# A change to a kernel

A Trainium2 kernel in raw Bass. Each change is traced through the code before it is run; then its result is given, and at the end why.

## The inputs

From the reference program:

~~~python
kernel_name = 'mk_conv_attn_hybrid_d2_conv_nchw128_bec5f7'
~~~

The reference program's inputs, by name, type and shape:

~~~text
x: float32 [32, 128, 32, 32]
L0_conv_weight: float32 [128, 128, 3, 3]
L0_conv_bias: float32 [128]
L1_attn_rx_theta: float32 [8]
L1_attn_ry_theta: float32 [8]
L1_attn_w_comb: float32 [128, 128]
L1_attn_b_comb: float32 [128]
L1_attn_w1: float32 [512, 8]
L1_attn_b1: float32 [512]
L1_attn_w2: float32 [128, 512]
L1_attn_b2: float32 [128]
L1_attn_g1: float32 [128]
L1_attn_beta1: float32 [128]
L1_attn_g2: float32 [128]
L1_attn_beta2: float32 [128]
L1_ffn_router_w: float32 [128, 8]
L1_ffn_router_b: float32 [8]
L1_ffn_expert_w: float32 [8, 128, 128]
L1_ffn_expert_b: float32 [8, 128]
~~~

## The kernel

This version passes the check below. Parts that the changes do not touch are left out, as marked.

~~~python
import math
from contextlib import ExitStack
import numpy as np
import concourse.bass as bass
from concourse import mybir
F32 = mybir.dt.float32
F16 = mybir.dt.float16
BF16 = mybir.dt.bfloat16
I32 = mybir.dt.int32
ALU = mybir.AluOpType
ACT = mybir.ActivationFunctionType
AX = mybir.AxisListType
IMAGES, C, SIDE, TOKENS = 32, 128, 32, 1024
PADDED = SIDE + 2
GROUP_CHANNELS = 4
BLOCKS = TOKENS // 128
HALF = TOKENS // 2
HEADS, D = 16, 8
QUADS = HEADS // 4
FEATURES, HIDDEN, CHUNKS = 8, 512, 4
# ... lines 21 to 27 left out
SPLIT = 1024.0
SCORE_SCALE = 1.0 / (math.sqrt(D) * SPLIT * SPLIT)
DATA_SCALE = 512.0
WEIGHT_SCALE = 2.0 ** 14
TINY = 1e-30
EXPONENT_BITS = 0x7F800000
PAIR_PRODUCTS = ((0, 0), (0, 1), (1, 0))
ROUND = 1.5 * 2.0 ** 23
TURN_HI = 6.28125
TURN_LO = 2.0 * math.pi - 6.28125
HALF_SINE = (0.7071067781556869, -0.029462767169504807, 0.00036827228376790403,
             -2.1886103953064436e-06, 7.195782692868076e-09)
EPS = 1e-5
# ... lines 41 to 84 stand in the diff
        return tuple(OFFSET)
    return tuple(stage for stage, ahead in OFFSET.items() if 0 <= step + ahead < IMAGES)
def before(step, count):
    if isinstance(step, int):
        return sum(count(stages_of(s)) for s in range(FIRST, step))
    each = count(tuple(OFFSET))
    return step * each + (before(STEADY_FIRST, count) - STEADY_FIRST * each)
def conv_hybrid(nc, x, conv_w, conv_b, group_mean, identity, theta, ry, w_comb, b_comb, w1, b1, w2, b2,
                g1, beta1, g2, beta2, router_w, router_b, expert_w, expert_b, earlier, out):
    ctx = ExitStack()
    with ctx:
        def sb(name, shape, dtype=F32):
            return ctx.enter_context(nc.sbuf_tensor(name, shape, dtype))
# ... lines 98 to 110 left out
        bias_hidden = sb("bias_hidden", [128, CHUNKS])
        w_project = sb("w_project", [128, CHUNKS, C])
# ... lines 113 to 130 left out
        image = sb("image", [C, TOKENS])
# ... lines 132 to 137 left out
        tokens = [sb(f"tokens_of{n}", [128, BLOCKS, C]) for n in range(UNROLL)]
        normed = [sb(f"normed_of{n}", [128, BLOCKS, C]) for n in range(UNROLL)]
# ... lines 140 to 144 left out
        key_rows, query_rows = ([nc.dram_tensor(f"{name}_rows{n}", (2 * 128, TOKENS), F16, kind="Internal").ap()
                                 for n in range(2)] for name in ("key", "query"))
        keys = sb("keys", [128, QUADS, TOKENS], F16)
# ... lines 148 to 154 left out
        context = sb("context", [128, BLOCKS, C])
# ... lines 156 to 167 left out
        hidden = sb("hidden", [128, CHUNKS, HALF])
        gated = hidden[:].rearrange("p (n j) t -> p n j t", n=2)
# ... lines 170 to 175 left out
        x2 = sb("x2", [128, BLOCKS, C])
        normed3, normed3_t = context, context_t
# ... lines 178 to 191 left out
        mixed = x2
# ... lines 193 to 199 left out
        bank = ctx.enter_context(nc.psum_tensor("bank", [128, HALF], F32))
# ... lines 201 to 206 left out
        job_ready = sem("job_ready")
        job_taken = sem("job_taken")
# ... lines 209 to 212 left out
        keys_moved = [sem(f"keys{n}_moved") for n in range(2)]
# ... lines 214 to 224 left out
        normed2_ready, x2_ready = sem("normed2_ready"), sem("x2_ready")
        feature_ready = sem("feature_ready")
        normed3_ready, normed3_split = sem("normed3_ready"), sem("normed3_split")
# ... lines 228 to 233 left out
        loads = [(raw_conv, conv_w), (bias_conv, conv_b.rearrange("c one -> one c").broadcast_to([128, C])),
                 (mean_of_group, group_mean), (ident, identity),
                 (shift, theta), (ry_angle[:, 0, :], ry), (w_combine, w_comb), (bias_combine, b_comb),
                 (w_hidden_rest[:, 0, :], w1), (bias_hidden, b1), (w_project, w2), (bias_project, b2), (gain1, g1),
                 (offset1, beta1), (gain2, g2), (offset2, beta2), (w_router, router_w),
                 (bias_router, router_b), (raw_expert, expert_w), (bias_expert, expert_b),
                 (is_earlier, earlier)]
        FILLS = 10
        MOVES = 4
        def everywhere(row):
            return row[:, :].unsqueeze(1).broadcast_to([128, BLOCKS // 2, row.shape[1]])
        def blocks_of(half):
            return slice(4 * half, 4 * half + 4)
# ... lines 247 to 253 stand in the diff
                engine.wait_ge(semaphore, value)
        def steps(engine, body):
            for step in range(FIRST, STEADY_FIRST):
                body(step, step % UNROLL)
            with engine.Fori(STEADY_FIRST, STEADY_END - UNROLL + 1, UNROLL) as first:
                for n in range(UNROLL):
                    body(first + n, (STEADY_FIRST + n) % UNROLL)
            for step in range(STEADY_END, LAST + 1):
                body(step, step % UNROLL)
        block = ctx.enter_context(nc.Block())
        @block.sync
        def _(sp):
            for tile, source in loads:
                sp.dma_start(tile if isinstance(tile, bass.AP) else tile[:], source).then_inc(weights_loaded, 16)
            sp.wait_ge(w_hidden_split, 1)
            for pairing in range(PARTS * PARTS):
                sp.dma_start(w_hidden[FEATURES * pairing:FEATURES * (pairing + 1), :],
                             w_hidden_part[:, pairing % PARTS, :]).then_inc(w_hidden_stacked, 16)
            def spill_keys(which):
                for n in range(2):
                    sp.dma_start(key_rows[which].rearrange("(h n s) t -> n h s t", n=2, s=2 * D)[n],
                                 turned[:, which, :]).then_inc(spill_done[which], 16)
                    sp.dma_start(query_rows[which].rearrange("(h n d) t -> n h d t", n=2, d=D)[n],
                                 turned[:, which, :]).then_inc(spill_done[which], 16)
            def move_keys(which):
                for q in range(2):
                    quad = 2 * which + q
                    for tile, rows_of in ((keys, key_rows[which]), (queries, query_rows[which])):
                        sp.dma_start(tile[:, quad, :],
                                     rows_of.rearrange("(n q s) t -> q n s t", q=2, s=STRIP)[q]) \
                            .then_inc(keys_moved[which], 16)
            def step_program(step, phase):
                stages = stages_of(step)
                jobs, base, where = job_counter(step)
                if "tail" in stages:
                    sp.wait_ge(job_taken, base + where["image", 1, 0] + 1)
                    sp.dma_start(out[step + OFFSET["tail"], :, :], image_out[:]).then_inc(image_stored, 16)
                if "attend" in stages:
                    if "tail" not in stages:
                        wait(sp, scores_ready, step * PAIRS)
                    sp.wait_ge(spill_done[1], 16 * MOVES * step + 16 * MOVES)
# ... lines 295 to 301 stand in the diff
                    for which in range(2):
                        sp.wait_ge(job_taken, base + where["key", which, 0] + 1)
                        spill_keys(which)
                    sp.wait_ge(spill_done[0], 16 * MOVES * at + 16 * MOVES)
                    move_keys(0)
            steps(sp, step_program)
            sp.wait_ge(image_stored, 16 * IMAGES)
        @block.tensor
        def _(pe):
            pe.wait_ge(weights_loaded, 16 * len(loads))
            pe.wait_ge(filled, FILLS)
            pe.wait_ge(w_hidden_stacked, 16 * PARTS * PARTS)
            pe.wait_ge(peaks_ready, 1)
# ... lines 315 to 322 left out
            def score_group(image_at, phase, group):
                quad, half, blk = where_is(group)
# ... lines 325 to 327 left out
                for head in range(4):
                    rows = slice(STRIP * head, STRIP * (head + 1))
                    pair = 2 * phase + 2 * group + head // 2
                    last = nc.tensor.matmul(scores[pair % 3][:, head % 2 * HALF:(head % 2 + 1) * HALF],
                                            keys[rows, quad, 128 * blk:128 * (blk + 1)],
                                            queries[rows, quad, half * HALF:(half + 1) * HALF],
# ... lines 334 to 336 left out
            def sum_group(image_at, phase, group, scored):
                quad, half, blk = where_is(group)
                unit = group // 16
                if group % 32 == 0:
                    pe.wait_ge(values_ready[group // 32], image_at + 1)
                if group % 16 == 0:
                    wait(pe, sums_saved, image_at * QUADS + unit)
                if not scored:
                    pe.wait_ge(probs_ready, image_at * PAIRS + (2 * group + 2))
                for head in range(4):
                    pair = 2 * phase + 2 * group + head // 2
                    last = nc.tensor.matmul(sums_acc[STRIP * head:STRIP * (head + 1), :],
                                            values[:, blk, 8 * (quad // 2) + 2 * head + quad % 2, :],
                                            probs[:, pair % RING, head % 2 * HALF:(head % 2 + 1) * HALF],
                                            start=(group % 16 == 0), stop=(group % 16 == 15))
                if group % 16 == 15:
                    last.then_inc(sums_ready, 1)
# ... lines 354 to 360 stand in the diff
                    last = nc.tensor.matmul(to[:, 0:1], mean_of_group[:], channel_stats[:, 0:1], start=True, stop=True)
                elif kind == "spread":
                    pe.wait_ge(deviation_ready, at + 1)
                    last = nc.tensor.matmul(to[:, 0:1], mean_of_group[:], group_stats[:, 2:3], start=True, stop=True)
# ... lines 365 to 371 stand in the diff
                                                padded[:, of_data, row:row + SIDE // 2, tap % 3:tap % 3 + SIDE],
                                                start=(n == 0), stop=(n == 26))
                elif kind in ("tokens", "turn_context", "turn_tokens", "image"):
                    if kind == "turn_tokens":
                        pe.wait_ge(normed3_ready, 2 * at + i + 1)
                    elif kind == "image":
                        pe.wait_ge(mixed_ready, BLOCKS * at + 4 * i + 4)
                    source = {"turn_context": context, "turn_tokens": normed3, "image": mixed}
                    for n in range(4):
                        blk = 4 * i + n
                        piece = layer0[:, 128 * blk:128 * (blk + 1)] if kind == "tokens" else source[kind][:, blk, :]
                        last = nc.tensor.transpose(to[:, 128 * n:128 * (n + 1)], piece, ident[:])
                elif kind == "key":
# ... lines 385 to 390 left out
                elif kind == "context":
# ... lines 392 to 397 left out
                elif kind == "combine":
# ... lines 399 to 402 left out
                elif kind == "features":
# ... lines 404 to 408 left out
                elif kind == "turn_gates":
                    pe.wait_ge(gates_ready, at + 1)
                    last = nc.tensor.transpose(to[:, 0:128], gates_wide[:].rearrange("p z a e -> p (z a e)"), ident[:])
                elif kind == "hidden":
                    last = nc.tensor.matmul(to[:, :], w_hidden[:, 128 * j:128 * (j + 1)],
                                            feature_t[:, i * HALF:(i + 1) * HALF], start=True, stop=True)
                elif kind == "project":
                    for m in range(PROJECT_PARTS[j], PROJECT_PARTS[j + 1]):
                        n, chunk = m // CHUNKS, m % CHUNKS
                        last = nc.tensor.matmul(to[:, 128 * n:128 * (n + 1)], hidden[:, chunk, 128 * n:128 * (n + 1)],
                                                w_project[:, chunk, :],
                                                start=(chunk == 0), stop=(chunk == CHUNKS - 1))
                elif kind == "route":
                    for blk in range(BLOCKS):
                        last = nc.tensor.matmul(to[:, EXPERTS * blk:EXPERTS * (blk + 1)],
                                                normed3_t[:, 128 * blk:128 * (blk + 1)],
                                                w_router[:], start=True, stop=True)
                elif kind == "expert_bias":
                    last = nc.tensor.matmul(to[:, :], gates_t[:],
                                            bias_expert[:, 4 * i:4 * i + 4, :].rearrange("p a c -> p (a c)"),
                                            start=True, stop=True)
                elif kind == "expert":
                    if i % 4 == 0 and j == 0:
                        pe.wait_ge(normed3_split, 2 * at + (i // 4 + 1))
                    for of_data, of_weight in PAIR_PRODUCTS:
# ... lines 434 to 440 stand in the diff
                jobs, base, where = job_counter(step)
                for group in range(GROUPS):
                    scored = False
                    if group + 2 < GROUPS:
                        if "attend" in stages:
                            score_group(step, phase, group + 2)
                            scored = True
# ... lines 448 to 460 stand in the diff
        def _(act):
            GATE_GROUP = 42
            def step_program(step, phase):
                stages = stages_of(step)
                for pair in range(PAIRS):
                    if pair == 2 * GATE_GROUP and "finish" in stages:
                        act.wait_ge(below_ready, step + OFFSET["finish"] + 1)
                        nc.scalar.activation(weight[:], below[:], ACT.Exp).then_inc(weight_ready, 1)
                    if "attend" in stages:
                        act.wait_ge(scores_ready, step * PAIRS + (pair + 1))
                        at = 2 * phase + pair
                        nc.scalar.activation(probs[:, at % RING, :], scores[at % 3][:, :], ACT.Exp,
                                             scale=SCORE_SCALE).then_inc(probs_ready, 1)
            steps(act, step_program)
        @block.gpsimd
        def _(pool):
# ... lines 477 to 487 left out
            def layer_rstd(layer, at, half):
                blocks = blocks_of(half)
                pool.wait_ge(stats_ready[layer], 2 * at + (half + 1))
# ... lines 491 to 494 left out
            def scale_x1(at, half):
                part = normed1[:, blocks_of(half), :]
                pool.wait_ge(normed1_ready, 2 * at + (half + 1))
                nc.gpsimd.tensor_tensor(part, part, everywhere(gain1), ALU.mult).then_inc(x1_scaled, 1)
                pool.wait_ge(x1_scaled, 2 * at + (half + 1))
                nc.gpsimd.tensor_tensor(x1_bias[:, blocks_of(half), :], part, everywhere(offset1_bias),
                                        ALU.add).then_inc(x1_bias_ready, 1)
            def add_x2(at, phase, half):
                part = normed2[:, blocks_of(half), :]
                pool.wait_ge(normed2_ready, 2 * at + (half + 1))
                link(nc.gpsimd.tensor_tensor(part, part, everywhere(gain2), ALU.mult))
                nc.gpsimd.tensor_tensor(x2[:, blocks_of(half), :], part, tokens[phase][:, blocks_of(half), :],
                                        ALU.add).then_inc(x2_ready, 1)
            def mix(base, where, blk):
                pool.wait_ge(job_taken, base + (where["expert", blk, 1] + 1))
# ... lines 510 to 514 left out
                                        ALU.add).then_inc(mixed_ready, 1)
            def make_angle(at, phase, half):
                blocks = blocks_of(half)
                pool.wait_ge(normed_ready, 2 * at + (half + 1))
                nc.gpsimd.tensor_tensor(angle[:, blocks, :], normed[phase][:, blocks, :], everywhere(shift),
                                        ALU.add).then_inc(angle_ready, 1)
            def bias_residuals(at, phase, half):
                blocks = blocks_of(half)
                pool.wait_ge(angle_ready, 2 * at + (half + 1))
                nc.gpsimd.tensor_tensor(normed[phase][:, blocks, :], normed[phase][:, blocks, :],
                                        everywhere(bias_combine), ALU.add).then_inc(normed_biased, 1)
                link(nc.gpsimd.tensor_tensor(tokens[phase][:, blocks, :], tokens[phase][:, blocks, :],
                                             everywhere(offset2), ALU.add))
            def step_program(step, phase):
# ... lines 529 to 541 stand in the diff
                    layer_rstd(3, finish, 0)
                    add_x2(finish, finish_phase, 1)
                    layer_rstd(3, finish, 1)
                if "pre" in stages:
                    pool.wait_ge(job_taken, base + (where["spread", 0, 0] + 1))
                    link(nc.gpsimd.tensor_tensor(group_rstd[:, 0:1], group_stats[:, 3:4], eps[:, 0:1], ALU.add))
                    nc.gpsimd.tensor_tensor(group_rstd[:, 1:2], group_rstd[:, 0:1], minus_half[:, 0:1],
                                            ALU.pow).then_inc(group_rstd_ready, 1)
                if "conv" in stages:
                    layer_rstd(0, conv, 0)
                    layer_rstd(0, conv, 1)
                    make_angle(conv, conv_phase, 0)
                    make_angle(conv, conv_phase, 1)
                if "finish" in stages:
# ... lines 556 to 564 stand in the diff
                    layer_rstd(1, step, 0)
                if "finish" in stages:
                    mix(base, where, 4)
                if "attend" in stages:
                    scale_x1(step, 0)
                if "finish" in stages:
                    mix(base, where, 5)
                    mix(base, where, 6)
                pool.sem_clear(pool_step)
            steps(pool, step_program)
        @block.vector
        def _(dve):
            done = [0]
# ... lines 578 to 595 left out
            def split(whole, parts, rest):
                link(nc.vector.tensor_copy(parts[0], whole))
                link(nc.vector.tensor_tensor(rest, whole, parts[0], ALU.subtract))
                link(nc.vector.tensor_copy(parts[1], rest))
                link(nc.vector.tensor_tensor(rest, rest, parts[1], ALU.subtract))
                return nc.vector.tensor_copy(parts[2], rest)
# ... lines 602 to 617 left out
            for n, raw in enumerate((raw_conv, raw_expert)):
# ... lines 619 to 633 left out
            for n, (raw, parts) in enumerate(((raw_conv, w_conv[:].rearrange("p v t c -> p v (t c)")),
                                              (raw_expert, w_expert[:]))):
                link(nc.vector.tensor_scalar(parts[:, 0, :], raw, weight_scale[:, n:n + 1], None, ALU.mult))
                nc.vector.scalar_tensor_tensor(parts[:, 1, :], raw, weight_scale[:, n:n + 1], parts[:, 0, :],
# ... lines 638 to 641 left out
            def channel_moments(at):
                dve.wait_ge(image_loaded, 16 * at + 16)
                nc.vector.bn_stats(pixel_stats[:, 0, :], image[:, 0:HALF])
                link(nc.vector.bn_stats(pixel_stats[:, 1, :], image[:, HALF:TOKENS]))
                nc.vector.bn_aggr(channel_stats[:], pixel_stats[:].rearrange("p a s -> p (a s)")).then_inc(moments_ready, 1)
            def normalise_image(at, part):
                by_row = layer0[:].rearrange("p (r c) -> p r c", c=SIDE)
                high, low = (padded[:, n, 1:SIDE + 1, 1:SIDE + 1] for n in range(2))
                if part == 0:
                    dve.wait_ge(group_rstd_ready, at + 1)
                    link(nc.vector.tensor_scalar(layer0[:], image[:], group_stats[:, 0:1], group_rstd[:, 1:2],
                                                 ALU.subtract, ALU.mult))
                elif part == 1:
                    link(nc.vector.tensor_scalar(high, by_row, DATA_SCALE, None, ALU.mult))
                else:
                    nc.vector.scalar_tensor_tensor(low, by_row, DATA_SCALE, high, ALU.mult,
                                                   ALU.subtract).then_inc(padded_ready, 1)
            def token_moments(layer, source, blocks, ends_half):
                for blk in blocks:
                    last = nc.vector.bn_stats(block_stats[:, layer, blk, :], source[:, blk, :])
                link(last)
                for blk in blocks:
                    last = nc.vector.bn_aggr(token_stats[:, layer, blk, :], block_stats[:, layer, blk, :])
                if ends_half:
                    last.then_inc(stats_ready[layer], 1)
            def normalise(layer, at, half, source, target):
                dve.wait_ge(rstd_ready[layer], 2 * at + (half + 1))
                for blk in range(4 * half, 4 * half + 4):
                    last = nc.vector.tensor_scalar(target[:, blk, :], source[:, blk, :], token_stats[:, layer, blk, 0:1],
                                                   rstd[:, layer, blk:blk + 1], ALU.subtract, ALU.mult)
                return last
# ... lines 673 to 689 left out
            def cosine_part(part, at):
                w, square, to = angle, turns, cosine
                if part == 0:
                    dve.wait_ge(angle_ready, 2 * at + 2)
                    link(nc.vector.tensor_scalar(turns, w, 1.0 / (2.0 * math.pi), ROUND, ALU.mult, ALU.add))
                elif part == 1:
                    link(nc.vector.tensor_scalar(turns, turns, ROUND, None, ALU.subtract))
                elif part == 2:
                    link(nc.vector.scalar_tensor_tensor(w, turns, -TURN_HI, w, ALU.mult, ALU.add))
                elif part == 3:
                    link(nc.vector.scalar_tensor_tensor(w, turns, -TURN_LO, w, ALU.mult, ALU.add))
                elif part == 4:
                    link(nc.vector.tensor_tensor(square, w, w, ALU.mult))
                elif part == 5:
                    link(nc.vector.tensor_scalar(to, square, HALF_SINE[4], None, ALU.mult))
                elif part < 9:
                    link(nc.vector.scalar_tensor_tensor(to, to, HALF_SINE[9 - part], square, ALU.add, ALU.mult))
                elif part == 9:
                    link(nc.vector.scalar_tensor_tensor(w, to, HALF_SINE[0], w, ALU.add, ALU.mult))
                elif part == 10:
                    link(nc.vector.tensor_tensor(square, w, w, ALU.mult))
                else:
                    link(nc.vector.tensor_scalar(to, square, -1.0, 1.0, ALU.mult, ALU.add))
            def cosine_products(first, end):
                by_head = scratch[:, 2, :].rearrange("p (h d) -> p h d", d=D)
                cos = [by_head[:, :, d] for d in range(D)]
                for d in range(first, end):
                    if d == 1:
                        nc.vector.tensor_tensor(product[:, :, 0], cos[1], cos[2], ALU.mult)
                        link(nc.vector.tensor_tensor(product[:, :, 1], cos[0], cos[1], ALU.mult))
                    else:
                        if d + 1 < D:
                            nc.vector.tensor_tensor(product[:, :, 0], product[:, :, 0], cos[d + 1], ALU.mult)
                        link(nc.vector.tensor_tensor(product[:, :, d], product[:, :, d - 1], cos[d], ALU.mult))
            def split_products(part):
                if part == 0:
# ... lines 726 to 739 left out
            def rank_experts(part):
                other, own = (logits[:].unsqueeze(2).broadcast_to(all_pairs),
                              logits[:].unsqueeze(3).broadcast_to(all_pairs))
                if part == 0:
                    link(nc.vector.tensor_reduce(top[:], logits[:], axis=AX.X, op=ALU.max))
                    nc.vector.tensor_tensor(below[:], logits[:], top[:].unsqueeze(2).broadcast_to(gate_shape),
                                            ALU.subtract).then_inc(below_ready, 1)
                    link(nc.vector.tensor_tensor(tied[:], other, own, ALU.is_equal))
                elif part == 1:
                    nc.vector.tensor_tensor(ahead_of[:], other, own, ALU.is_gt)
                    link(nc.vector.tensor_tensor(tied[:], tied[:], is_earlier[:].unsqueeze(1).broadcast_to(all_pairs),
                                                 ALU.mult))
                else:
                    link(nc.vector.tensor_tensor(ahead_of[:], ahead_of[:], tied[:], ALU.add))
                    link(nc.vector.tensor_reduce(rank[:], ahead_of[:], axis=AX.X, op=ALU.add))
            def weigh_experts(at):
                dve.wait_ge(weight_ready, at + 1)
                link(nc.vector.scalar_tensor_tensor(chosen[:], rank[:], float(CHOSEN), weight[:], ALU.is_lt, ALU.mult))
                link(nc.vector.tensor_reduce(chosen_sum[:], chosen[:], axis=AX.X, op=ALU.add))
                link(nc.vector.reciprocal(chosen_inv[:], chosen_sum[:]))
                nc.vector.tensor_tensor(gates, chosen[:], chosen_inv[:].unsqueeze(2).broadcast_to(gate_shape),
                                        ALU.mult).then_inc(gates_ready, 1)
# ... lines 762 to 764 left out
            def split_normed3(half):
                columns = slice(half * HALF, (half + 1) * HALF)
                high, low = (normed3_halves[:, n, columns] for n in range(2))
                link(nc.vector.tensor_scalar(high, normed3_t[:, columns], DATA_SCALE, None, ALU.mult))
                nc.vector.scalar_tensor_tensor(low, normed3_t[:, columns], DATA_SCALE, high, ALU.mult,
                                               ALU.subtract).then_inc(normed3_split, 1)
            def save_sums(at, unit):
                which, half = unit // 2, unit % 2
                dve.wait_ge(sums_ready, QUADS * at + (unit + 1))
                nc.vector.tensor_copy(sums[:, which, half * HALF:(half + 1) * HALF],
                                      sums_acc[:, :]).then_inc(sums_saved, 1)
            def take(step, phase, base, stage, kind, i, j, number):
                at = step + OFFSET[stage]
                kept = (phase + OFFSET[stage]) % UNROLL
# ... lines 779 to 782 left out
                def taken(instruction):
                    instruction.then_inc(job_taken, 1)
                def before_that(semaphore, value):
                    wait(dve, semaphore, value)
                if kind == "key":
                    before_that(spill_done[i], 16 * MOVES * at)
                elif kind == "image" and i == 0:
                    before_that(image_stored, 16 * at)
                elif kind == "combine" and i == 0:
                    before_that(normed_biased, 2 * at + 2)
                elif kind == "project":
                    before_that(x1_bias_ready, 2 * at + (i + 1))
                elif kind == "expert" and j == 0:
                    before_that(mixed_ready, BLOCKS * at + (i - 1))
                dve.wait_ge(job_ready, base + (number + 1))
                if kind == "mean":
                    taken(nc.vector.tensor_copy(group_stats[:, 0:1], frm[:, 0:1]))
                    dve.wait_ge(job_taken, base + (number + 1))
# ... lines 801 to 804 left out
                elif kind == "spread":
                    taken(nc.vector.tensor_copy(group_stats[:, 3:4], frm[:, 0:1]))
                elif kind == "conv":
                    taken(nc.vector.scalar_tensor_tensor(layer0[:, columns], frm[:, :], unscale[:, 0:1],
                                                         image[:, columns], ALU.mult, ALU.add))
                elif kind == "tokens":
                    taken(nc.vector.tensor_tensor(tokens[kept][:, blocks, :], by_token, everywhere(bias_conv), ALU.add))
                elif kind == "key":
                    taken(nc.vector.tensor_copy(turned[:, i, :], frm[:, :].bitcast(F16)))
                elif kind == "context":
# ... lines 815 to 818 left out
                    taken(nc.vector.tensor_tensor(
                        context[:, 2 * i:2 * i + 2, :].rearrange("p a (h q d) -> p (a h) q d", q=2, d=D),
                        by_pair[:, :, 0:2 * (D + 1)].rearrange("p h (q e) -> p h q e", q=2)[:, :, :, 0:D],
                        inverse.unsqueeze(3).broadcast_to([128, 16, 2, D]), ALU.mult))
                elif kind == "turn_context":
                    taken(nc.vector.tensor_copy(context_t[:, columns], frm[:, :]))
                elif kind == "combine":
                    taken(nc.vector.tensor_tensor(attended[:, blocks, :], by_token, normed[kept][:, blocks, :], ALU.add))
                elif kind == "features":
                    taken(nc.vector.tensor_copy(feature_t[:], frm[0:STACK, :].bitcast(BF16)))
                elif kind == "hidden":
                    taken(nc.vector.tensor_scalar(hidden[:, j, :], frm[:, :], bias_hidden[:, j:j + 1], 0.0,
                                                  ALU.add, ALU.max))
                elif kind == "project":
                    taken(nc.vector.tensor_tensor(projected[:, blocks, :], by_token, x1_bias[:, blocks, :], ALU.add))
                elif kind == "turn_tokens":
                    taken(nc.vector.tensor_copy(normed3_t[:, columns], frm[:, :]))
                elif kind == "route":
# ... lines 837 to 839 left out
                elif kind == "turn_gates":
                    taken(nc.vector.tensor_copy(gates_t[:], frm[0:BLOCKS * EXPERTS, 0:128]))
                elif kind == "expert_bias":
                    taken(nc.vector.tensor_tensor(mixed[:, blocks, :], by_token, x2[:, blocks, :], ALU.add))
                elif kind == "expert":
                    taken(nc.vector.tensor_tensor(
                        gated[:, i % 2, j, :].rearrange("p (a c) -> p a c", a=4), by_token,
                        gates_unscaled[:, i, 4 * j:4 * j + 4].unsqueeze(2).broadcast_to([128, 4, C]), ALU.mult))
                elif kind == "image":
                    taken(nc.vector.tensor_copy(image_out[:, columns], frm[:, :]))
            def step_program(step, phase):
                stages = stages_of(step)
                jobs, base, where = job_counter(step)
                done[0] = 0
                pre, conv, keyed, finish = (step + OFFSET[stage] for stage in ("pre", "conv", "keys", "finish"))
                kept = (phase + OFFSET["conv"]) % UNROLL
# ... lines 856 to 864 stand in the diff
                        if group == 56:
                            made("combine", 0, 1)
                            token_moments(1, attended, range(0, 4), True)
                        if group == 58:
                            normalise(1, step, 0, attended, normed1).then_inc(normed1_ready, 1)
                    if "finish" in stages:
                        if group == 6:
                            made("combine", 1, 1)
                            token_moments(1, attended, range(4, 8), True)
                        if group == 8:
                            normalise(1, finish, 1, attended, normed1).then_inc(normed1_ready, 1)
                        if group == 10:
                            feature_cosines(finish)
                        if group == 11:
                            stack_features()
                        if group == 20:
                            made("project", 0, 2)
                            token_moments(2, projected, range(0, 2), False)
                        if group == 21:
# ... lines 884 to 961 stand in the diff
def kernel(x, L0_conv_weight, L0_conv_bias, L1_attn_rx_theta, L1_attn_ry_theta, L1_attn_w_comb, L1_attn_b_comb,
           L1_attn_w1, L1_attn_b1, L1_attn_w2, L1_attn_b2, L1_attn_g1, L1_attn_beta1, L1_attn_g2, L1_attn_beta2,
           L1_ffn_router_w, L1_ffn_router_b, L1_ffn_expert_w, L1_ffn_expert_b):
    import concourse.bacc as bacc
    from concourse.bass_utils import run_bass_kernel_spmd
    def rows(row, times=1):
        return np.tile(np.asarray(row)[None, :], (128, times))
    bias_blocks = np.zeros((BLOCKS, EXPERTS, BLOCKS, C), np.float32)
    for blk in range(BLOCKS):
        bias_blocks[blk, :, blk, :] = np.asarray(L1_ffn_expert_b)
    laid_out = {
        "x": np.asarray(x).reshape(IMAGES, C, TOKENS),
        "conv_w": np.asarray(L0_conv_weight).transpose(1, 2, 3, 0).reshape(C, 9 * C),
# ... lines 975 to 983 left out
        "b1": np.asarray(L1_attn_b1).reshape(CHUNKS, 128).T,
        "w2": np.asarray(L1_attn_w2).reshape(C, CHUNKS, 128).transpose(2, 1, 0),
# ... lines 986 to 994 left out
        "earlier": np.tile(np.tril(np.ones((EXPERTS, EXPERTS), np.float32), -1)[None], (128, 1, 1)),
# ... lines 996 to 998 left out
    for name, array in laid_out.items():
        array = np.ascontiguousarray(array)
        arrays[f"in_{name}"] = array
        args.append(nc.dram_tensor(f"in_{name}", array.shape, mybir.dt.from_np(array.dtype), kind="ExternalInput").ap())
# ... lines 1003 to 1006 left out
~~~

## The check

Each version is built for the chip and then run in the instruction-level simulator with its race detector on. The run must end, and the outputs must be finite and agree with the reference within bounds. A version can fail by a data race, a semaphore race, a deadlock, NaN or inf, wrong values, a read of memory that it has not written, or a refusal by the build. The simulator fills memory that was never written with NaN and refuses most reads of bytes that still belong to an earlier tile.

## Change 1, to the kernel above

~~~diff
--- before.py
+++ after.py
@@ -41,44 +41,43 @@
 FIRST, LAST = -3, IMAGES + 1
 OFFSET = {"pre": 3, "conv": 2, "keys": 1, "attend": 0, "finish": -1, "tail": -2}
 STEADY_FIRST, STEADY_END, UNROLL = 2, IMAGES - 3, 3
-MID, END = 0, 1
 def schedule():
-    jobs = [(0, END, "tail", "expert", 7, 1)]
-    jobs += [(1 + n, END, "finish", "context", 2 + n, 0) for n in range(2)]
-    jobs += [(3, END, "finish", "turn_context", 1, 0)]
-    jobs += [(4 + n, END, "finish", "combine", 1, n) for n in range(2)]
-    jobs += [(6 + n, END, "conv", "conv", 0, n) for n in range(5)]
-    jobs += [(11, END, "tail", "image", 1, 0)]
-    jobs += [(12, END, "finish", "features", 0, 0)]
-    jobs += [(13 + 7 * i + j, END, "finish", "hidden", i, j) for i in range(2) for j in range(CHUNKS)]
-    jobs += [(17 + 7 * i + n, END, "finish", "project", i, n) for i in range(2) for n in range(3)]
-    jobs += [(27 + n, END, "conv", "conv", 1, n) for n in range(5)]
-    jobs += [(32 + 3 * i, END, "finish", "turn_tokens", i, 0) for i in range(2)]
-    jobs += [(33 + i, END, "conv", "tokens", i, 0) for i in range(2)]
-    jobs += [(36, END, "finish", "route", 0, 0)]
-    jobs += [(37 + i, END, "keys", "key", i, 0) for i in range(2)]
-    jobs += [(39, MID, "pre", "mean", 0, 0), (40, MID, "pre", "spread", 0, 0)]
-    jobs += [(40, END, "finish", "turn_gates", 0, 0)]
-    jobs += [(41 + i, END, "finish", "expert_bias", i, 0) for i in range(2)]
-    jobs += [(at, END, "finish", "expert", n // 2, n % 2)
-             for n, at in enumerate((43, 44, 45, 46, 47, 48, 49, 53, 57, 58, 59, 60, 61, 62, 63))]
-    jobs += [(50 + n, END, "attend", "context", n, 0) for n in range(2)]
-    jobs += [(52, END, "attend", "turn_context", 0, 0)]
-    jobs += [(54 + n, END, "attend", "combine", 0, n) for n in range(2)]
-    jobs += [(56, END, "finish", "image", 0, 0)]
-    return sorted(jobs, key=lambda job: job[0:2])
+    jobs = [(0, "tail", "expert", 7, 1)]
+    jobs += [(1 + n, "finish", "context", 2 + n, 0) for n in range(2)]
+    jobs += [(3, "finish", "turn_context", 1, 0)]
+    jobs += [(4 + n, "finish", "combine", 1, n) for n in range(2)]
+    jobs += [(6 + n, "conv", "conv", 0, n) for n in range(5)]
+    jobs += [(11, "tail", "image", 1, 0)]
+    jobs += [(12, "finish", "features", 0, 0)]
+    jobs += [(13 + 7 * i + j, "finish", "hidden", i, j) for i in range(2) for j in range(CHUNKS)]
+    jobs += [(17 + 7 * i + n, "finish", "project", i, n) for i in range(2) for n in range(3)]
+    jobs += [(27 + n, "conv", "conv", 1, n) for n in range(4)]
+    jobs += [(31 + 3 * i, "finish", "turn_tokens", i, 0) for i in range(2)]
+    jobs += [(32 + i, "conv", "tokens", i, 0) for i in range(2)]
+    jobs += [(35, "finish", "route", 0, 0)]
+    jobs += [(36 + i, "keys", "key", i, 0) for i in range(2)]
+    jobs += [(38, "pre", "mean", 0, 0), (39, "pre", "spread", 0, 0)]
+    jobs += [(40, "finish", "turn_gates", 0, 0)]
+    jobs += [(41 + i, "finish", "expert_bias", i, 0) for i in range(2)]
+    jobs += [(at, "finish", "expert", n // 2, n % 2)
+             for n, at in enumerate((43, 44, 45, 46, 47, 48, 49, 53, 56, 57, 58, 60, 61, 62, 63))]
+    jobs += [(50 + n, "attend", "context", n, 0) for n in range(2)]
+    jobs += [(52, "attend", "turn_context", 0, 0)]
+    jobs += [(54 + n, "attend", "combine", 0, n) for n in range(2)]
+    jobs += [(59, "finish", "image", 0, 0)]
+    return sorted(jobs, key=lambda job: job[0])
 JOBS = schedule()
-LAST_PART = {"conv": 4, "combine": 1, "project": 2}
-CONV_PARTS = (0, 5, 10, 15, 21, 27)
+CONV_PARTS = ((0, 5, 10, 15, 21, 27), (0, 7, 14, 21, 27))
 PROJECT_PARTS = (0, 5, 10, 16)
-def is_whole(kind, j):
-    return j == LAST_PART.get(kind, j)
+def is_whole(kind, i, j):
+    parts = {"conv": len(CONV_PARTS[i % 2]) - 1, "combine": 2, "project": len(PROJECT_PARTS) - 1}
+    return j == parts.get(kind, j + 1) - 1
 def numbered(stages):
     out, number = [], 0
-    for group, position, stage, kind, i, j in JOBS:
+    for group, stage, kind, i, j in JOBS:
         if stage in stages:
-            out.append((group, position, stage, kind, i, j, number))
-            number += is_whole(kind, j)
+            out.append((group, stage, kind, i, j, number))
+            number += is_whole(kind, i, j)
     return out, number
 def stages_of(step):
     if not isinstance(step, int):
@@ -247,7 +246,7 @@
         def job_counter(step):
             jobs, _ = numbered(stages_of(step))
             base = before(step, lambda stages: numbered(stages)[1])
-            where = {(kind, i, j): number for _, _, _, kind, i, j, number in jobs}
+            where = {(kind, i, j): number for _, _, kind, i, j, number in jobs}
             return jobs, base, where
         def wait(engine, semaphore, value):
             if not isinstance(value, int) or value > 0:
@@ -295,7 +294,7 @@
                     move_keys(1)
                 if "pre" in stages:
                     if "conv" in stages:
-                        sp.wait_ge(job_taken, base + where["conv", 1, LAST_PART["conv"]] + 1)
+                        sp.wait_ge(job_taken, base + where["conv", 1, 3] + 1)
                     sp.dma_start(image[:], x[step + OFFSET["pre"], :, :]).then_inc(image_loaded, 16)
                 if "keys" in stages:
                     at = step + OFFSET["keys"]
@@ -354,7 +353,7 @@
             def job(step, base, where, stage, kind, i, j, number):
                 at = step + OFFSET[stage]
                 to = bank
-                if kind not in LAST_PART or j == 0:
+                if j == 0 or kind == "expert":
                     wait(pe, job_taken, base + number)
                 if kind == "mean":
                     pe.wait_ge(moments_ready, at + 1)
@@ -365,7 +364,7 @@
                 elif kind == "conv":
                     if j == 0:
                         pe.wait_ge(padded_ready, at + 1)
-                    for n in range(CONV_PARTS[j], CONV_PARTS[j + 1]):
+                    for n in range(CONV_PARTS[i][j], CONV_PARTS[i][j + 1]):
                         tap, (of_weight, of_data) = n // 3, PAIR_PRODUCTS[n % 3]
                         row = i * SIDE // 2 + tap // 3
                         last = nc.tensor.matmul(to[:, :], w_conv[:, of_weight, tap, :],
@@ -434,7 +433,7 @@
                         last = nc.tensor.matmul(to[:, :], normed3_halves[:, of_data, 128 * i:128 * (i + 1)],
                                                 w_expert[:, of_weight, j * HALF:(j + 1) * HALF],
                                                 start=(of_data + of_weight == 0), stop=(of_data == 1))
-                if is_whole(kind, j):
+                if is_whole(kind, i, j):
                     last.then_inc(job_ready, 1)
             def step_program(step, phase):
                 stages = stages_of(step)
@@ -448,13 +447,10 @@
                     elif "keys" in stages:
                         score_group(step + 1, (phase + 1) % UNROLL, group + 2 - GROUPS)
                         scored = True
-                    for at, position, stage, kind, i, j, number in jobs:
-                        if at == group and position == MID:
-                            job(step, base, where, stage, kind, i, j, number)
                     if "attend" in stages:
                         sum_group(step, phase, group, scored)
-                    for at, position, stage, kind, i, j, number in jobs:
-                        if at == group and position == END:
+                    for at, stage, kind, i, j, number in jobs:
+                        if at == group:
                             job(step, base, where, stage, kind, i, j, number)
             steps(pe, step_program)
         @block.scalar
@@ -529,13 +525,18 @@
                 stages = stages_of(step)
                 jobs, base, where = job_counter(step)
                 done[0] = 0
-                finish, conv = step + OFFSET["finish"], step + OFFSET["conv"]
-                finish_phase, conv_phase = (phase + OFFSET["finish"]) % UNROLL, (phase + OFFSET["conv"]) % UNROLL
+                finish, keyed, conv = (step + OFFSET[stage] for stage in ("finish", "keys", "conv"))
+                finish_phase, keyed_phase, conv_phase = ((phase + OFFSET[stage]) % UNROLL
+                                                         for stage in ("finish", "keys", "conv"))
                 if "tail" in stages:
                     mix(base, where, 7)
                 if "finish" in stages:
                     layer_rstd(1, finish, 1)
                     scale_x1(finish, 1)
+                if "keys" in stages:
+                    bias_residuals(keyed, keyed_phase, 0)
+                    bias_residuals(keyed, keyed_phase, 1)
+                if "finish" in stages:
                     layer_rstd(2, finish, 0)
                     add_x2(finish, finish_phase, 0)
                     layer_rstd(2, finish, 1)
@@ -556,9 +557,6 @@
                     mix(base, where, 0)
                     mix(base, where, 1)
                     mix(base, where, 2)
-                if "conv" in stages:
-                    bias_residuals(conv, conv_phase, 0)
-                    bias_residuals(conv, conv_phase, 1)
                 if "finish" in stages:
                     mix(base, where, 3)
                 if "attend" in stages:
@@ -856,9 +854,6 @@
                 def made(*which):
                     dve.wait_ge(job_taken, base + (where[which] + 1))
                 for group in range(GROUPS):
-                    for at, position, stage, kind, i, j, number in jobs:
-                        if at == group and position == MID:
-                            take(step, phase, base, stage, kind, i, j, number)
                     if "attend" in stages:
                         if group == 1:
                             place_values(1, step, 0)
@@ -884,78 +879,77 @@
                             token_moments(2, projected, range(2, 4), True)
                         if group == 24:
                             normalise(2, finish, 0, projected, normed2).then_inc(normed2_ready, 1)
+                        if group == 26:
+                            dve.wait_ge(x2_ready, 2 * finish + 1)
+                            token_moments(3, x2, range(0, 4), True)
                         if group == 27:
                             made("project", 1, 2)
                             token_moments(2, projected, range(4, 8), True)
+                            normalise(3, finish, 0, x2, normed3).then_inc(normed3_ready, 1)
                         if group == 28:
-                            dve.wait_ge(x2_ready, 2 * finish + 1)
-                            token_moments(3, x2, range(0, 4), True)
-                        if group == 29:
                             normalise(2, finish, 1, projected, normed2).then_inc(normed2_ready, 1)
                         if group == 30:
-                            normalise(3, finish, 0, x2, normed3).then_inc(normed3_ready, 1)
-                        if group == 32:
                             dve.wait_ge(x2_ready, 2 * finish + 2)
                             token_moments(3, x2, range(4, 8), True)
+                        if group == 32:
+                            normalise(3, finish, 1, x2, normed3).then_inc(normed3_ready, 1)
                         if group == 34:
-                            normalise(3, finish, 1, x2, normed3).then_inc(normed3_ready, 1)
-                        if group == 35:
                             made("turn_tokens", 0, 0)
                             split_normed3(0)
-                        if group == 37:
+                        if group == 35:
+                            made("turn_tokens", 1, 0)
+                            split_normed3(1)
+                        if group == 36:
                             made("route", 0, 0)
                             rank_experts(0)
+                        if group == 37:
+                            rank_experts(1)
                         if group == 38:
-                            rank_experts(1)
+                            rank_experts(2)
                         if group == 39:
-                            rank_experts(2)
+                            weigh_experts(finish)
                         if group == 40:
-                            weigh_experts(finish)
-                        if group == 41:
                             unscale_gates(finish)
-                            split_normed3(1)
                     if "keys" in stages:
-                        if group in (13, 14):
-                            cosine_part(group - 5, keyed)
+                        if group == 5:
+                            cosine_part(9, keyed)
+                        if group == 7:
+                            cosine_part(10, keyed)
+                        if group == 9:
+                            cosine_part(11, keyed)
+                        if 12 <= group < 15:
+                            cosine_products(group - 11, group - 10)
                         if group == 16:
-                            cosine_part(10, keyed)
+                            cosine_products(4, 5)
                         if group == 17:
-                            cosine_part(11, keyed)
-                            cosine_products(1, 2)
+                            cosine_products(5, 7)
                         if group == 18:
-                            cosine_products(2, 4)
-                        if group == 19:
-                            cosine_products(4, 5)
-                        if group in (22, 23):
-                            cosine_products(group - 17, group - 16)
-                        if group == 25:
                             cosine_products(7, 8)
                             split_products(0)
-                        if group == 26:
+                        if group == 19:
                             split_products(1)
                         if group == 33:
                             place_values(0, step, 2)
                     if "pre" in stages:
-                        if group == 36:
+                        if group == 35:
                             channel_moments(pre)
-                        if 44 <= group < 47:
-                            normalise_image(pre, group - 44)
                     if "conv" in stages:
+                        if 2 <= group < 5:
+                            normalise_image(conv, group - 2)
                         if group in (41, 42):
                             half = group - 41
                             made("tokens", half, 0)
                             token_moments(0, tokens[kept], range(4 * half, 4 * half + 4), True)
-                        if group in (43, 45):
-                            half = (group - 43) // 2
+                        if group in (43, 44):
+                            half = group - 43
                             normalise(0, conv, half, tokens[kept], normed[kept]).then_inc(normed_ready, 1)
-                        if 49 <= group < 56:
-                            cosine_part(group - 49, conv)
-                        if group == 57:
-                            cosine_part(7, conv)
+                        for part, at in enumerate((46, 47, 48, 50, 53, 55, 57, 59, 61)):
+                            if group == at:
+                                cosine_part(part, conv)
                     if "attend" in stages and group % 16 == 15:
                         save_sums(step, group // 16)
-                    for at, position, stage, kind, i, j, number in jobs:
-                        if at == group and position == END and is_whole(kind, j):
+                    for at, stage, kind, i, j, number in jobs:
+                        if at == group and is_whole(kind, i, j):
                             take(step, phase, base, stage, kind, i, j, number)
                 dve.sem_clear(vector_step)
             steps(dve, step_program)
~~~

### Trace

1. The hunks, in order.
- Schedule: drops `MID`/`END`. Conv half 1 goes from 5 parts to 4. tokens, turn_tokens, route, key, mean, spread, expert and image change groups. `is_whole(kind, i, j)` replaces the `LAST_PART` form.
- `job_counter`: the tuple loses one field.
- SP: the image load waits on `where["conv", 1, 3]`.
- PE `job`: the condition on the `job_taken` wait becomes `if j == 0 or kind == "expert":`. This guards the PSUM tensor `bank`.
- PE conv: indexes `CONV_PARTS[i][j]`. The increment of `job_ready` uses the new `is_whole`.
- PE step: the MID loop before `sum_group` goes.
- Pool: `bias_residuals` moves from the conv stage to the keys stage (`normed`, `tokens`, `normed_biased`).
- DVE: the MID loop goes. Layer 2/3 moments, ranking, cosine parts and products change groups. `normalise_image` moves to the conv stage of the next step (`layer0`, `padded`, `group_stats`, `group_rstd`).

2. Schedule numbers. The expert groups are 43 to 49, 53, 56, 57, 58, 60 to 63, which is 15 entries for n = 0..14. context is 50, 51; turn_context 52; combine 54, 55; image 59. No two jobs share a group. Conv half 0 has groups 6 to 10 with bounds (0, 5, 10, 15, 21, 27). Half 1 has groups 27 to 30 with (0, 7, 14, 21, 27). Both cover all 27 products, `start=(n == 0)` and `stop=(n == 26)`.

3. `is_whole`. For conv i=0 the part count is 5, so j=4 is whole; for i=1 it is 4, so j=3. combine j=1 and project j=2 are whole. For every other kind `parts.get(kind, j + 1) - 1` is j, so every such job is whole, "hidden" j = 0..3 included. SP's key `("conv", 1, 3)` exists and carries the number of the whole job. Counting is consistent.

4. Does the new guard on the bank still cover every job that starts a new use of it? The old line was `if kind not in LAST_PART or j == 0:`, with LAST_PART holding conv, combine and project. So every other kind waited at every j. The new line waits when j is 0, or for "expert". The kinds with j above 0 are: expert (exempted), conv, combine and project (continuation parts), and hidden, from `jobs += [(13 + 7 * i + j, "finish", "hidden", i, j) for i in range(2) for j in range(CHUNKS)]`. Hidden j = 1, 2, 3 is neither j = 0 nor "expert", so `wait(pe, job_taken, base + number)` is skipped for groups 14, 15, 16 and 21, 22, 23.

5. What these jobs do to the bank. `to = bank` is one tensor [128, HALF] F32, that is 512 × 4 = 2048 bytes per partition, one bank. The hidden matmul writes all of `to[:, :]` with `start=True`. DVE reads all of it: `nc.vector.tensor_scalar(hidden[:, j, :], frm[:, :], bias_hidden[:, j:j + 1], 0.0, ...)`, then increments `job_taken`. `frm` is set on left-out lines of `take`; `bank` is the only target `job` writes, so the evacuation must read it.
First trip: step 1 is the first with finish (image 0). At group 13, hidden (0,0) with number k waits `job_taken >= base + k`, writes, and increments `job_ready` to base+k+1. DVE waits for that and starts its read. At group 14 PE reaches hidden (0,1), number k+1, which should wait for base+k+1 but has no wait, and writes the same 2 KiB.

6. Is there some other order between DVE's read of (0,0) and PE's write of (0,1)? Between them on PE stand group 14's `score_group` and `sum_group`. `sum_group` waits `values_ready` only when `group % 32 == 0` and `sums_saved` only when `group % 16 == 0`; group 14 is neither. `probs_ready` comes from ACT, whose `step_program` waits only for `below_ready` and `scores_ready`; `below_ready` is met at pair 84, group 42. Lines 325 to 327 and 334 to 336 of `score_group` are left out, but its operands are keys, queries, scores and probs; nothing printed links them to `job_taken`. The hidden job's own branch prints no wait: its lines are only the matmul over `w_hidden` and `feature_t`. So nothing printed orders (0,1) after the read of (0,0).
For (0,3) at group 16, `sums_saved` orders PE behind DVE's save at group 15, which stands after the takes at 13 and 14 but before the take of (0,2) at 15. That pair too is unordered. In the second half, groups 21, 22 and 23 meet no such wait at all.
The Trainium skill's PSUM page states that TensorE writing and VectorE reading one bank × quadrant at once raises a collision and is not arbitrated. The finding is a write-after-read race in PSUM.

7. `normalise_image` in the next step. Image 0: step -3 makes the mean (38), the spread (39) and, on Pool, `group_rstd`; step -2 group 2 waits `group_rstd_ready, at + 1` = 1. The next write of `group_stats` is at group 38 of step -2, after it. `image` is not reloaded before `job_taken` of conv (1,3). `padded` is filled at groups 3 and 4, and conv at 6 waits `padded_ready`. `layer0`'s previous readers, the transposes at 32 and 33, were taken in the step before. Closed.

8. `bias_residuals` one step later. For image m it runs in step m-1; combine 0 runs at group 55 of step m and waits `normed_biased, 2 * at + 2`. It waits `angle_ready`, which follows both reads on DVE and Pool's own make_angle. `tokens` slot reuse: image m+3 is written at group 32 of step m+1, and DVE passes `x2_ready, 2 * finish + 2` at group 30, after `add_x2` has read that slot. Closed.

9. Could the layer 2/3 order deadlock? At group 27 DVE publishes `stats_ready[2]` = 2f+2 before it waits for `rstd_ready[3]`. Pool does layer_rstd(2, 1) and then layer_rstd(3, 0), whose statistics came at group 26. At 28 `normed2_ready` feeds add_x2 half 1, awaited at 30. No cycle.

10. Remaining moves. split_normed3(0) at 34 follows turn_tokens 0 at 31, and half 1 at 35 follows 34. The route at 35 precedes ranking at 36. image 0 at 59 needs 4 mixes, the last fed by the expert at 53. Expert (7,0) at 63 needs 6, fed by (5,1) at 60 and normed1 at 58. Cosine parts 0 to 8 then 9 to 11 run in order, and products follow at 12 to 18. Whether feature_cosines at group 10 touches `cosine` lies in left-out lines; before the change it ran while `angle`, `turns` and `cosine` were all live.

11. Weighing. The only fault found is the lost `job_taken` wait for hidden j = 1..3, met first in step 1 at group 14. It is absent on every schedule, so a race detector sees PE's write to `bank` unordered with DVE's read. Wrong values in `hidden` could follow but come later than the report. The forecast is a data race on the PSUM bank.

Verdict before the run: it fails with a data race (chance of passing: 4 in 100).

### Result

The version failed with a data race.

~~~text
PsumBankConflict: PSUM bank conflict (core 0): PE WRITE(bank) and the earlier DVE READ(bank) both use PSUM bank 7, partitions 0-31, and nothing orders them: the earlier instruction is DVE instruction #311 and engine PE is only synchronized with DVE instructions through #308.
Prior Instruction I-12711 : DVE TensorScalarPtr wait:S[job_ready]>=35 out=[dt.float32@hidden_set:[[2048, 128], [1, 512]]] in=[dt.float32@bank_set:[[512, 128], [1, 512]], dt.float32@bias_hidden_set:[[4, 128], [1, 1]], 0] op0=AluOpType.add reverse0=False op1=AluOpType.max reverse1=False apply_transpose=False is_tensor_scalar_addr=False is_scalar_tensor_tensor=False is_tensor_tensor_scan=False negate_second_output=False  update:S[job_taken]++1
Current Instruction I-1449 :  PE Matmult out=[dt.float32@bank_set:[[512, 128], [1, 512]]] in=[dt.bfloat16@feature_t_set:[[1024, 72], [1, 512]], dt.bfloat16@w_hidden_set+128:[[512, 72], [1, 128]]] start_tensor_calc=True stop_tensor_calc=True tile_size=(128, 128) tile_position=(0, 0)  update:S[job_ready]++1
~~~

## Trying a fix

Steps 4 to 6 found it: DVE #311, with `bias_hidden` and `hidden` at offset 0, reads hidden (0,0) from `bank`; PE's matmul at `w_hidden_set+128` is hidden (0,1), synchronized with DVE only through #308. The guard must wait for every hidden j.

~~~diff
--- before.py
+++ after.py
@@ -354,5 +354,5 @@
                 at = step + OFFSET[stage]
                 to = bank
-                if j == 0 or kind == "expert":
+                if j == 0 or kind in ("expert", "hidden"):
                     wait(pe, job_taken, base + number)
                 if kind == "mean":
~~~

Hidden (0,1) now waits for `base + number`, the count that DVE's read of (0,0) completes; the other j likewise. Only conv, combine and project continuation parts stay exempt, as before the change. DVE takes each hidden job in its own group, so no cycle appears. The residual risk is a fault behind this one, in left-out lines such as `feature_cosines` or `wait` helpers in the moved stages. Chance of passing: 90 in 100.

The patched version passed the check.

The pass bears out that the missing wait for "hidden" was the fault that stopped the run; the patched version was not run on a chip. The patch cures it: PE's write comes after DVE's read of the preceding job. It adds no wait that the kernel before the change lacked, and it leaves the new schedule and conv split intact. It gives up the unsafe overlap within "hidden". The check reported no further fault. The `wait` helper, which the try names with the left-out lines, is printed as context in the diff.

## Why change 1 failed

The rule that decides the case is that the accesses of two engines to one PSUM bank in the same 32-partition quadrant must be ordered, whichever job the bytes belong to; it is in the message and on the Trainium skill's PSUM page. Before the change, `kind not in LAST_PART` protected these jobs, since "hidden" was never in that table. A run of the failing version on a chip could go wrong: by the skill such a collision is not arbitrated, and colliding reads mostly return wrong data.

The trace in hindsight. The forecast of a data race on the bank was right, and steps 4 to 6 decided it. The value 35 places the read in step 1: 28 whole jobs come in the steps before it and six more in step 1 before hidden (0,0), so its wait is 28 + 6 + 1. Step 5 rested partly on the left-out definition of `frm`, and step 6 on the left-out lines of `score_group`; the message settles both for this pair. Step 6 is false where it says that nothing printed links the operands of `score_group` to `job_taken`: SP has `sp.wait_ge(job_taken, base + where["key", which, 0] + 1)` before `spill_keys(which)`, and `move_keys` follows the spills. The keys scored at group 14 wait there only for jobs before hidden (0,0), so the conclusion holds. Step 6 also lists probs, which the printed matmul of `score_group` does not use. Step 1 is false in listing the layer 2 moments as moved: of layer 2 only `normalise` of half 1 moved, from group 29 to group 28. Step 10 left open whether `feature_cosines` touches `cosine`; the pass of the patched version, which keeps that schedule, shows that the checker found no fault there.

To carry over. When a guard on a shared PSUM bank is rewritten from job kinds to an index test, check for every kind whether that index means a further part of one job, which is evacuated only after its last part, or a new, separately evacuated job that still needs the wait.
